# A change to a kernel

A Trainium2 kernel in raw Bass. Each change is traced through the code before it is run; then its result is given, and at the end why.

## The inputs

From the reference program:

~~~python
kernel_name = 'mk_macaron_d2_jaxref_r8_249a4c'
~~~

The reference program's inputs, by name, type and shape:

~~~text
L0_attn_x: float32 [2, 1024, 128]
L0_attn_W_qkv: float32 [384, 128]
L0_attn_W_out: float32 [128, 128]
L0_attn_b_out: float32 [128]
L0_ffn_Wqkv: float32 [6, 128, 3072]
L0_ffn_q_scale: float32 [6, 64]
L0_ffn_k_scale: float32 [6, 64]
L0_ffn_Wo: float32 [6, 1024, 128]
L0_ffn_ln_g: float32 [6, 128]
L0_ffn_ln_b: float32 [6, 128]
L0_ffn_W1: float32 [6, 128, 682]
L0_ffn_b1: float32 [6, 682]
L0_ffn_W2: float32 [6, 341, 128]
L0_ffn_b2: float32 [6, 128]
L1_attn_w_q: float32 [128, 128]
L1_attn_w_k: float32 [128, 128]
L1_attn_w_v: float32 [128, 128]
L1_attn_w_o: float32 [128, 128]
L1_attn_b_o: float32 [128]
L1_attn_ln_g: float32 [128]
L1_attn_ln_b: float32 [128]
L1_ffn_w_router: float32 [8, 128]
L1_ffn_w_fc: float32 [8, 64, 128]
L1_ffn_w_proj: float32 [8, 128, 64]
~~~

## The kernel

This version passes the check below. Parts that the changes do not touch are left out, as marked.

~~~python
from contextlib import ExitStack
import concourse.bass as bass
from concourse import mybir
ALU = mybir.AluOpType
ACT = mybir.ActivationFunctionType
AX = mybir.AxisListType
F32 = mybir.dt.float32
F32R = mybir.dt.float32r
BF16 = mybir.dt.bfloat16
I32 = mybir.dt.int32
P = 128
D = 128
HALF = D // 2
BATCH = 2
SEQ = 1024
TPB = SEQ // P
TILES = BATCH * TPB
DEPTH = 6
HEADS = 16
DH = 64
RH = DH // 2
WIN = 32
INNER = HEADS * DH
BLK = P // WIN
NWIN = 2 * WIN
DI = int(D * 4 * 2 / 3)
FC = [(0, P), (P, P), (2 * P, DI - 2 * P)]
LAST = DI - 2 * P
SLOTS = 20
NEG = -1e35
LN_EPS = 1e-5
LIN_EPS = 1e-6
PAIRS = HEADS // 2
NT = DEPTH * TILES
NG = NT // 4
NE = 8
EH = 64
H2 = 16
DK = D // H2
GQ = 4
NKB = SEQ // P
def slot(t):
    return t + 1 + (t >> 3)
STAGES = [("macaron", 0), ("linear", 0), ("macaron", 1), ("experts", 0), ("attention", 0), ("experts", 1)]
PARTS = dict(projected=4, squared=4, turned=4, v_projected=2, v_kept=2, qk_turned=4, qk_kept=4, added=2, summed=2,
             qk_rotated=2, p_turned=2, pT_kept=2, aT_kept=2, unit_gate=3, unit_up=3, gelu=3, gated=3)
FIRST_STEP, STEPS = -3, NT + 10
NEWTON = 6
MAGIC = 1597463007.0
class Counts:
    def __init__(self, macaron):
        self.macaron = macaron
    def part(self, n, name, i=0):
        return PARTS.get(name, 1) * (self.macaron * NT + n) + i + 1
    def group(self, g, name, i=0):
        return PARTS.get(name, 1) * (self.macaron * NG + g) + i + 1
    def step(self, s):
        return self.macaron * STEPS + s - FIRST_STEP + 1
    def paired(self, n):
        return 96 * (self.macaron * NT + n + 1)
    def shifted(self, n):
        return 32 * (self.macaron * NT // 2 + n // 2 + 1)
    def masked(self, n):
        return self.macaron * (NT - 1) + n
    def mixed(self, s):
        return self.macaron * (NT + 7) + s - FIRST_STEP + 1
def build(nc, x_in, W, const, maskc, out):
    with ExitStack() as ctx:
        def sb(name, shape, dt=F32):
            return ctx.enter_context(nc.sbuf_tensor(name, shape, dt))
        sems = {}
        def sem(name):
            if name not in sems:
                sems[name] = ctx.enter_context(nc.semaphore(name))
            return sems[name]
        psum = ctx.enter_context(nc.psum_tensor("psum", [P, 8, 512], F32))
        bank = [psum[:, i, :] for i in range(8)]
        X = sb("X", [P, SLOTS, D])
        Y = sb("Y", [P, TILES, D])
# ... lines 80 to 82 left out
        identb = sb("identb", [P, P], BF16)
        mask = sb("mask", [P, NWIN], BF16)
        maskf = sb("maskf", [P, 2, NWIN])
        half = sb("half", [P, 32])
        eps = sb("eps", [P, TILES])
# ... lines 88 to 103 left out
        rt = sb("rt", [P, 33])
        qT = sb("qT", [P, PAIRS, P])
        kT = sb("kT", [P, 2, PAIRS, P])
        V = [sb(f"V{i}", [P, 2, PAIRS, DH]) for i in range(3)]
        Vs = sb("Vs", [P, 2, PAIRS, DH])
        scratch = sb("scratch", [P, 3, INNER])
        prob = scratch[:, 0, :]
        pT = scratch[:, 1, :].rearrange("p (h q) -> p h q", h=PAIRS)
        xnT = scratch[:, 2, :].rearrange("p (g t) -> p g t", g=2)
        nmax = sb("nmax", [P, HEADS])
        den = sb("den", [P, HEADS])
        rden = sb("rden", [P, HEADS])
        aT = sb("aT", [P, PAIRS, P])
        zs = sb("zs", [P, 2, HALF])
        zn = sb("zn", [P, D])
        off = sb("off", [P, 1])
        st6 = sb("st6", [P, 2, 6])
        mv = sb("mv", [P, 2])
        gel = sb("gel", [P, 3, 512])
        gT = sb("gT", [P, 3, 512])
        def flat(buf):
            names = "abcde"[0:len(buf.shape) - 1]
            return buf if len(names) == 1 else buf.rearrange("p %s -> p (%s)" % (" ".join(names), " ".join(names)))
        raw_w = flat(turn1[:, :, :, :, :]).rearrange("p (m d) -> p m d", d=P)
        raw_r = zn
        masks = flat(turn2[:, :, :, :, :])[:, 0:2 * NWIN]
        sel = flat(turn2[:, :, :, :, :])[0:NE, 1024:1024 + 4 * P].rearrange("p (a b) -> p a b", a=4)
        quarter = flat(turn2[:, :, :, :, :])[:, 256:256 + P]
        LOADS = 16 * 19
        stt = sb("stt", [P, TILES, 6])
        mva = sb("mva", [P, TILES + 2, 2])
        rstda = sb("rstda", [P, TILES])
        wT = sb("wT", [P, 16, P])
        wrT = sb("wrT", [P, NE])
        bias = sb("bias", [P, D])
        at_bias = w1[0][:, 0:3 * D].rearrange("p (a f) -> p a f", f=D)
        kvT = sb("kvT", [P, D])
        mixk = sb("mixk", [P, D + 1])
        ones = sb("ones", [P, 1])
        zden = sb("zden", [P, 4, 2])
        selb = sb("selb", [NE, 4, P], BF16)
        erank = sb("erank", [P, NE])
        lmax = sb("lmax", [P, 4])
        cand = sb("cand", [P, 4, NE])
        onehot = sb("onehot", [P, 4, NE])
        onehotT = w1[1][0:NE, 0:2 * P].bitcast(BF16).rearrange("p (a t) -> p a t", t=P)
        stackc = sb("stackc", [P, 4])
        qst = [sb(f"qst{i}", [P, SEQ], F32R) for i in range(2)]
        kst = [sb(f"kst{i}", [P, SEQ], F32R) for i in range(2)]
        mrow = [sb(f"mrow{i}", [P, 512], F32R) for i in range(2)]
        onesr = sb("onesr", [P, P], F32R)
        orec = sb("orec", [P, 4, GQ])
        phase = sem("phase_done")
        def finish_phase(eng, n):
            eng.drain().then_inc(phase, 1)
            eng.wait_ge(phase, 4 * n)
        def finish_phase_dve(dve, n):
            finish_phase(dve, n)
            dve.memset(spare[:, :], 0.0)
        END = len(STAGES) + 2
        def bc(ap, n):
            return ap.unsqueeze(2).broadcast_to([ap.shape[0], ap.shape[1], n])
        def sync_program(sp):
            ld = sem("const_loaded")
            sp.dma_start(ident[:, :], const[:, 0:128]).then_inc(ld, 16)
            sp.dma_start(rope[:, :, :, :].rearrange("p a t d -> p (a t d)"),
                         const[:, 384:384 + 4 * TPB * DH]).then_inc(ld, 16)
            xv = x_in.rearrange("b (s p) f -> p (b s) f", p=P)
            sp.dma_start(X[:, 1:TPB + 1, :], xv[:, 0:TPB, :]).then_inc(ld, 16)
            sp.dma_start(X[:, TPB + 2:2 * TPB + 2, :], xv[:, TPB:, :]).then_inc(ld, 16)
            sp.dma_start(masks, maskc[:, 0:2 * NWIN]).then_inc(ld, 16)
            for i, (name, m) in enumerate((("L0_attn_W_qkv", 3), ("L0_attn_W_out", 1), ("L1_attn_w_q", 1),
                                           ("L1_attn_w_k", 1), ("L1_attn_w_v", 1), ("L1_attn_w_o", 1))):
                at = [0, 3, 4, 5, 6, 7][i]
                sp.dma_start(raw_w[:, at:at + m, :], W[name].rearrange("(m p) d -> p m d", p=P)).then_inc(ld, 16)
            sp.dma_start(raw_w[:, 8:12, :], W["L1_ffn_w_fc"].rearrange("(m e) h d -> (e h) m d", m=4)).then_inc(ld, 16)
            sp.dma_start(raw_w[:, 12:16, :].rearrange("p m (e h) -> p (m e) h", e=2),
                         W["L1_ffn_w_proj"].rearrange("e d h -> d e h")).then_inc(ld, 16)
            sp.dma_start(raw_r[0:NE, :], W["L1_ffn_w_router"]).then_inc(ld, 16)
            sp.dma_start(bias[:, :], W["L0_attn_b_out"].partition_broadcast(P)).then_inc(ld, 16)
            sp.dma_start(erank[:, :], maskc[:, 2 * NWIN:2 * NWIN + NE]).then_inc(ld, 16)
            sp.dma_start(stackc[:, :], maskc[:, 2 * NWIN + NE:2 * NWIN + NE + 4]).then_inc(ld, 16)
            sp.dma_start(sel[:, :, :].rearrange("p a b -> p (a b)"),
                         maskc[0:NE, 2 * NWIN + NE + 4:2 * NWIN + NE + 4 + 4 * P]).then_inc(ld, 16)
            sp.dma_start(quarter, const[:, 384 + 4 * TPB * DH:384 + 4 * TPB * DH + P]).then_inc(ld, 16)
            for layer in range(2):
                load_attention_weights(sp, layer)
                load_unit_weights(sp, layer)
            for c in range(2):
                at = Counts(c)
                pair_values(sp, at, 0)
                for n in range(NT):
                    if on(n + 1):
                        pair_values(sp, at, n + 1)
                    shift_tile(sp, at, n)
                    layer, tile = DEPTH * c + n // TILES, n % TILES
                    if tile == TILES - 1 and layer < 2 * DEPTH - 2:
                        load_attention_weights(sp, layer + 2)
                    if tile == 8 and 1 <= layer <= 2 * DEPTH - 2:
                        before = Counts((layer - 1) // DEPTH)
                        sp.wait_ge(sem("unit_out"), before.group((layer - 1) % DEPTH * 4 + 3, "unit_out"))
                        load_unit_weights(sp, layer + 1)
            sp.wait_ge(sem("unit_out"), Counts(1).group(NG - 5, "unit_out"))
            for i, name in enumerate(("L1_attn_b_o", "L1_attn_ln_g", "L1_attn_ln_b")):
                sp.dma_start(at_bias[:, i, :], W[name].partition_broadcast(P)).then_inc(sem("late_loaded"), 16)
# ... lines 209 to 213 left out
        def shift_tile(sp, at, n):
            y, z = Y[:, n % TILES, HALF:D], zs[:, n % 2, :]
            sp.wait_ge(sem("attn_added"), at.part(n, "attn_added"))
            if n >= 2:
                sp.wait_ge(sem("unit_normed"), at.part(n - 2, "unit_normed"))
            sp.dma_start(z[1:P, :], y[0:P - 1, :]).then_inc(sem("shifted%d" % (n % 2)), 16)
            row = zero_row if n % TPB == 0 else Y[P - 1:P, n % TILES - 1, HALF:D]
            sp.dma_start(z[0:1, :], row).then_inc(sem("shifted%d" % (n % 2)), 16)
        def pair_values(sp, at, n):
            to, done = Vs, sem("values_paired")
            sp.wait_ge(sem("v_kept"), at.part(n, "v_kept", 1))
            if n or at.macaron:
                sp.wait_ge(sem("attended"), at.part(n - 1, "attended"))
            for e in range(2):
                even, odd = DH * e, DH * e + WIN
                sp.dma_start(to[even:even + WIN, :, :, :], V[n % 3][even:even + WIN, :, :, :]).then_inc(done, 16)
                sp.dma_start(to[odd:odd + WIN, 1, :, :], V[n % 3][odd:odd + WIN, 0, :, :]).then_inc(done, 16)
                back = V[(n if starts_batch(n) else n - 1) % 3]
                sp.dma_start(to[odd:odd + WIN, 0, :, :], back[odd:odd + WIN, 1, :, :]).then_inc(done, 16)
        zero_row = const[1:2, 384 + 4 * TPB * DH:384 + 4 * TPB * DH + HALF]
        AW = 11
        def load_attention_weights(sp, layer):
            i, s, of = layer % 2, sem("attn_weights%d" % (layer % 2)), layer % DEPTH
            sp.dma_start(wqkv[i][:, :], W["Wqkv"][of, :, :]).then_inc(s, 16)
            rows = W["Wo"][of, :, :].rearrange("(x i e d) f -> x e d i f", x=2, i=4, e=2)
            for e in range(2):
                for x in range(2):
                    r0 = DH * (e ^ x)
                    sp.dma_start(wo[i][r0:r0 + DH, 4 * e:4 * e + 4, :], rows[x, e, :, :, :]).then_inc(s, 16)
            for w, name in enumerate(("q_scale", "k_scale")):
                f = W[name][of, :]
# ... lines 245 to 247 left out
        UW = 12
        def load_unit_weights(sp, layer):
            i, s, of = layer % 2, sem("unit_weights%d" % (layer % 2)), layer % DEPTH
            sp.dma_start(w1[i][:, :], W["W1"][of, :, :]).then_inc(s, 16)
            sp.dma_start(w2[i][:, 0:2, :], W["W2"][of, 0:2 * P, :].rearrange("(c p) f -> p c f", p=P)).then_inc(s, 16)
            sp.dma_start(w2[i][0:LAST, 2, :], W["W2"][of, 2 * P:DI, :]).then_inc(s, 16)
            sp.dma_start(w2[i][LAST:LAST + 1, 2, :], W["b2"][of:of + 1, :]).then_inc(s, 16)
            sp.dma_start(lng[:, i:i + 1], W["ln_g"][of, :].unsqueeze(1)).then_inc(s, 16)
            sp.dma_start(lnb[:, i:i + 1], W["ln_b"][of, :].unsqueeze(1)).then_inc(s, 16)
            for h in range(2):
                for j, (c0, m) in enumerate(FC):
                    sp.dma_start(b1[0:m, i, 3 * h + j:3 * h + j + 1],
                                 W["b1"][of, h * DI + c0:h * DI + c0 + m].unsqueeze(1)).then_inc(s, 16)
        S_BANK, PT_BANK = (0, 1), (0, 1)
        QK_BANK, V_BANK, GATE_BANK, UP_BANK = (2, 3, 4, 2), (3, 4), (2, 3, 4), (2, 3, 4)
        OUT_BANK, TURN_BANK, WO_BANK, MIX_BANK, UNIT_BANK = (5, 6), (7, 5, 6, 7), 5, 6, 7
        ZN_AT = P
        def on(n):
            return 0 <= n < NT
        def starts_batch(n):
            return n % TPB == 0
        def gate_group(s):
            return (s - 8) // 4 if s % 4 == 0 and 0 <= (s - 8) // 4 < NG else None
        def up_group(s):
            return gate_group(s - 1)
        def out_group(s):
            return gate_group(s - 2)
        def two_blocks(block, back):
            rows, cols = list(block.ap)
            return bass.AP(block.tensor, block.offset, [rows, [back, 2], cols])
        def macaron_pe(pe, c):
            at = Counts(c)
            part, mixed = at.part, at.mixed
            emptied = {}
            def refill(b, *by):
                for name, count in emptied.get(b, []):
                    pe.wait_ge(sem(name), count)
                emptied[b] = by
            def project_qk(n, q):
                b = QK_BANK[q]
                refill(b, ("turned", part(n, "turned", q)))
                w, a = q // 2, q % 2
                w0 = INNER * w + RH * a
                pe.matmul(bank[b][:, :], xT[:, n // TPB % 2, bass.ts(n % TPB, P)],
                          wqkv[n // TILES % 2][:, INNER * w:INNER * w + INNER].rearrange(
                              "p (h a d) -> p h a d", a=2, d=RH)[:, :, a, :],
                          start=True, stop=True).then_inc(sem("projected"), 1)
            def project_v(n, i):
                b = V_BANK[i]
                refill(b, ("v_kept", part(n, "v_kept", i)))
                t0 = P * (n % TPB) + 64 * i
                wv = wqkv[n // TILES % 2][:, 2 * INNER:3 * INNER].rearrange("p (h e d) -> p h e d", e=2, d=DH)
                for e in range(2):
                    mm = pe.matmul(bank[b][DH * e:DH * e + DH, :], xT[:, n // TPB % 2, t0:t0 + 64], wv[:, :, e, :],
                                   start=True, stop=True, skip_group_check=True)
                mm.then_inc(sem("v_projected"), 1)
            def turn_qk(n, i):
                w = i // 2
                b = TURN_BANK[i]
                refill(b, ("qk_kept", part(n, "qk_kept", i)))
                pe.wait_ge(sem("qk_rotated"), part(n, "qk_rotated", w))
                for j in range(4):
                    p = 4 * (i % 2) + j
                    mm = pe.transpose(bank[b][:, P * j:P * j + P], qkr[:, w, P * p:P * p + P], ident[:, :])
                mm.then_inc(sem("qk_turned"), 1)
            def scores(n):
                if n:
                    pe.wait_ge(sem("masked"), at.masked(n))
                pe.wait_ge(sem("qk_kept"), part(n, "qk_kept", 3))
                for e in range(0 if n else 2):
                    pe.matmul(bank[S_BANK[e]][:, :].rearrange("p (h k) -> p h k", h=PAIRS), identb[:, :],
                              mask[:, :].unsqueeze(1).broadcast_to([P, PAIRS, NWIN]),
                              start=True, stop=False, skip_group_check=True)
                for p in range(PAIRS):
                    for w in range(BLK):
                        for e in range(2):
                            r0 = DH * e
                            out = bank[S_BANK[e]][WIN * w:WIN * w + WIN, NWIN * p:NWIN * p + NWIN]
                            q = qT[r0:r0 + DH, p, WIN * w:WIN * w + WIN]
                            k = kT[r0:r0 + DH, n % 2, p, :]
                            if w % 2:
                                keys = k[:, WIN * (w - 1):WIN * (w + 1)]
                            elif w == 0 and starts_batch(n):
                                out, keys = out[:, 0:WIN], k[:, 0:WIN]
                            else:
                                back = -WIN if w else (1 - 2 * (n % 2)) * PAIRS * P + P - WIN
                                keys = two_blocks(k[:, WIN * w:WIN * w + WIN], back)
                            mm = pe.matmul(out, q, keys, start=False, stop=True, skip_group_check=True)
                mm.then_inc(sem("scores"), 1)
            def attend(n, half):
                for i in (2 * half, 2 * half + 1):
                    for w in range(BLK):
                        for x in range(2):
                            for e in range(2):
                                p, r0, o0 = 4 * x + i, DH * e, DH * (e ^ x)
                                v = V[n % 3] if w % 2 else Vs
                                rows = WIN if w == 0 and starts_batch(n) else NWIN
                                mm = pe.matmul(bank[OUT_BANK[e]][o0:o0 + DH, P * i + WIN * w:P * i + WIN * w + WIN],
                                               v[r0:r0 + rows, w // 2, p, :],
                                               pT[r0:r0 + rows, p, WIN * w:WIN * w + WIN],
                                               start=True, stop=True, skip_group_check=True)
                if half:
                    mm.then_inc(sem("attended"), 1)
            def turn_p(n, i):
                b = PT_BANK[i]
                if i == 0:
                    pe.wait_ge(sem("normalised"), part(n, "normalised"))
                for j in range(4):
                    p = 4 * i + j
                    mm = pe.matmul(bank[b][:, P * j:P * j + P], prob[:, P * p:P * p + P], ident[:, :], start=(j == 0),
                                   stop=True, is_transpose=True, skip_group_check=True)
                mm.then_inc(sem("p_turned"), 1)
            def project_out(n):
                refill(WO_BANK, ("attn_added", part(n, "attn_added")))
                pe.wait_ge(sem("aT_kept"), part(n, "aT_kept", 1))
                for p in range(PAIRS):
                    mm = pe.matmul(bank[WO_BANK][:, 0:D], aT[:, p, :], wo[n // TILES % 2][:, p, :], start=(p == 0),
                                   stop=(p == PAIRS - 1))
                mm.then_inc(sem("attn_out"), 1)
            def feed_forward(s):
                g = gate_group(s)
                if g is not None:
                    layer = DEPTH * c + g // 4
                    if g % 4 == 0:
                        pe.wait_ge(sem("unit_weights%d" % (layer % 2)), 16 * UW * (layer // 2 + 1))
                    pe.wait_ge(sem("xnT_kept"), part(4 * g + 3, "xnT_kept"))
                    for i, (c0, m) in enumerate(FC):
                        refill(GATE_BANK[i], ("gelu", at.group(g, "gelu", i)))
                        pe.matmul(bank[GATE_BANK[i]][0:m, :], w1[layer % 2][:, DI + c0:DI + c0 + m], xnT[:, g % 2, :],
                                  start=True, stop=True).then_inc(sem("unit_gate"), 1)
                g = up_group(s)
                if g is not None:
                    layer = DEPTH * c + g // 4
                    for i, (c0, m) in enumerate(FC):
                        refill(UP_BANK[i], ("gated", at.group(g, "gated", i)))
                        pe.matmul(bank[UP_BANK[i]][0:m, :], w1[layer % 2][:, c0:c0 + m], xnT[:, g % 2, :],
                                  start=True, stop=True).then_inc(sem("unit_up"), 1)
                g = out_group(s)
                if g is not None:
                    layer = DEPTH * c + g // 4
                    refill(UNIT_BANK, ("unit_added", at.group(g, "unit_added")))
                    for i in range(3):
                        m = P if i < 2 else LAST + 1
                        pe.wait_ge(sem("gated"), at.group(g, "gated", i))
                        for q in range(4):
                            mm = pe.matmul(bank[UNIT_BANK][:, P * q:P * q + P], gT[0:m, i, P * q:P * q + P],
                                           w2[layer % 2][0:m, i, :], start=(i == 0 and q == 0), stop=(i == 2),
                                           skip_group_check=True)
                    mm.then_inc(sem("unit_out"), 1)
            def step(s):
                x, u, k, t, o, v, z = s + 3, s + 2, s + 1, s, s - 1, s - 2, s - 4
                if s >= NT:
                    feed_forward(s)
                if on(t):
                    scores(t)
                if on(u):
                    if u % TILES == 0:
                        layer = DEPTH * c + u // TILES
                        pe.wait_ge(sem("attn_weights%d" % (layer % 2)), 16 * AW * (layer // 2 + 1))
                    pe.wait_ge(sem("xT_kept"), part(u, "xT_kept"))
                    for q in range(3):
                        project_qk(u, q)
                if on(o):
                    pe.wait_ge(sem("pT_kept"), part(o, "pT_kept", 1))
                    pe.wait_ge(sem("v_kept"), part(o, "v_kept", 1))
                    pe.wait_ge(sem("values_paired"), at.paired(o))
                    for i in range(2):
                        refill(OUT_BANK[i], ("aT_kept", part(o, "aT_kept", i)))
                    attend(o, 0)
                if on(k):
                    turn_qk(k, 0)
                if on(o):
                    attend(o, 1)
                if on(u):
                    project_qk(u, 3)
                if on(k):
                    project_v(k, 0)
                    turn_qk(k, 1)
                    turn_qk(k, 2)
                    project_v(k, 1)
                    turn_qk(k, 3)
                if on(t):
                    turn_p(t, 0)
                    turn_p(t, 1)
                if on(o):
                    project_out(o)
                if on(x) or on(z):
                    b = MIX_BANK
                    filled = []
                    if on(x):
                        filled.append(("xT_kept", part(x, "xT_kept")))
                    if on(z):
                        filled.append(("xnT_kept", part(z, "xnT_kept")))
                    refill(b, *filled)
                    if on(x):
                        if x >= TILES:
                            pe.wait_ge(sem("unit_added"), at.group((x - TILES) // 4, "unit_added"))
                        mm = pe.transpose(bank[b][:, 0:P], Y[:, x % TILES, :], ident[:, :])
                    if on(z):
                        pe.wait_ge(sem("unit_normed"), part(z, "unit_normed"))
                        mm = pe.transpose(bank[b][:, ZN_AT:ZN_AT + P], zn[:, :], ident[:, :])
                    mm.then_inc(sem("mixed"), 1)
                if s < NT:
                    feed_forward(s)
            for s in range(FIRST_STEP, FIRST_STEP + STEPS):
                step(s)
        def four(b):
            return bank[b][:, :].rearrange("p (a b) -> p a b", a=4)
        def macaron_act(act, c):
            at = Counts(c)
            part, mixed = at.part, at.mixed
            def square(n, q):
                act.wait_ge(sem("projected"), part(n, "projected", q))
                if q % 2 == 0 and on(n - 1):
                    act.wait_ge(sem("summed"), part(n - 1, "summed", q // 2))
                act.activation(sq[:, q // 2, q % 2, :, :], bank[QK_BANK[q]][:, :].rearrange("p (h d) -> p h d", d=RH),
                               ACT.Square).then_inc(sem("squared"), 1)
            def keep_qk(n, i):
                act.wait_ge(sem("qk_turned"), part(n, "qk_turned", i))
                if i == 0 and on(n - 1):
                    act.wait_ge(sem("scores"), part(n - 1, "scores"))
                h0 = 4 * (i % 2)
                dst = qT[:, h0:h0 + 4, :] if i < 2 else kT[:, n % 2, h0:h0 + 4, :]
                act.activation(dst, four(TURN_BANK[i]), ACT.Copy).then_inc(sem("qk_kept"), 1)
            def keep_v(n, i):
                act.wait_ge(sem("v_projected"), part(n, "v_projected", i))
                act.activation(V[n % 3][:, i, :, :], bank[V_BANK[i]][:, :].rearrange("p (h d) -> p h d", d=DH),
                               ACT.Copy).then_inc(sem("v_kept"), 1)
            def feed_forward(s):
                g = gate_group(s)
                if g is not None:
                    lay = (DEPTH * c + g // 4) % 2
                    for i, (c0, m) in enumerate(FC):
                        act.wait_ge(sem("unit_gate"), at.group(g, "unit_gate", i))
                        act.activation(gel[0:m, i, :], bank[GATE_BANK[i]][0:m, :], ACT.Gelu,
                                       bias=b1[0:m, lay, 3 + i:4 + i]).then_inc(sem("gelu"), 1)
            def step(s):
                x, u, k, t, o, v, z = s + 3, s + 2, s + 1, s, s - 1, s - 2, s - 4
                if s >= NT:
                    feed_forward(s)
                if on(u):
                    square(u, 0)
                    square(u, 1)
                if on(t):
                    act.wait_ge(sem("centred"), part(t, "centred"))
                    act.activation(prob[:, :], prob[:, :], ACT.Exp).then_inc(sem("exp_done"), 1)
                if on(u):
                    square(u, 2)
                if on(k):
                    keep_qk(k, 0)
                if on(z):
                    act.wait_ge(sem("unit_offset"), part(z, "unit_offset"))
                    if on(z - 1):
                        act.wait_ge(sem("mixed"), mixed(s - 1))
                    act.activation(zn[:, 0:HALF], Y[:, z % TILES, 0:HALF], ACT.Identity, bias=off[:, :],
                                   scale=rn[:, 32:33])
                    act.activation(zn[:, HALF:D], zs[:, z % 2, :], ACT.Identity, bias=off[:, :],
                                   scale=rn[:, 32:33]).then_inc(sem("unit_normed"), 1)
                if on(o):
                    act.wait_ge(sem("attended"), part(o, "attended"))
                    for i in range(2):
                        act.activation(aT[:, 4 * i:4 * i + 4, :], four(OUT_BANK[i]), ACT.Copy).then_inc(
                            sem("aT_kept"), 1)
                if on(u):
                    square(u, 3)
                if on(k):
                    keep_v(k, 0)
                    keep_qk(k, 1)
                    keep_qk(k, 2)
                    keep_v(k, 1)
                    keep_qk(k, 3)
                if on(t):
                    for i in range(2):
                        act.wait_ge(sem("p_turned"), part(t, "p_turned", i))
                        act.activation(pT[:, 4 * i:4 * i + 4, :], four(PT_BANK[i]), ACT.Copy).then_inc(
                            sem("pT_kept"), 1)
                if on(t) and on(t + 1):
                    act.wait_ge(sem("pT_kept"), part(t, "pT_kept", 1))
                    both = psum[:, S_BANK[0]:S_BANK[0] + 2, :].rearrange("p a b -> p (a b)")
                    act.activation(both.rearrange("p (h k) -> p h k", k=NWIN),
                                   maskf[:, int(starts_batch(t + 1)), :].unsqueeze(1).broadcast_to([P, HEADS, NWIN]),
                                   ACT.Copy).then_inc(sem("masked"), 1)
                if on(x) or on(z):
# ... lines 531 to 536 left out
                if on(z):
# ... lines 538 to 541 left out
                    act.activation(xnT[:, z // 4 % 2, P * (z % 4):P * (z % 4) + P], bank[MIX_BANK][:, ZN_AT:ZN_AT + P],
                                   ACT.Identity, bias=lnb[:, lay:lay + 1], scale=lng[:, lay:lay + 1]).then_inc(
                        sem("xnT_kept"), 1)
                if s < NT:
                    feed_forward(s)
            for s in range(FIRST_STEP, FIRST_STEP + STEPS):
                step(s)
        def macaron_dve(dve, c):
            at = Counts(c)
            part, mixed = at.part, at.mixed
            def rotate(n, q):
                w, a = q // 2, q % 2
                dve.wait_ge(sem("squared"), part(n, "squared", q))
                if on(n - 1) and a == 0:
                    dve.wait_ge(sem("qk_rotated"), part(n - 1, "qk_rotated", w))
                if q == 0:
# ... lines 558 to 584 left out
            def lengths(n, w):
                dve.wait_ge(sem("squared"), part(n, "squared", 2 * w + 1))
                dve.tensor_reduce(ss[:, 16 * w:16 * w + 16], sq[:, w, :, :, :].rearrange("p a h d -> p h a d"),
                                  AX.XY, ALU.add).then_inc(sem("summed"), 1)
            def feed_forward(s):
# ... lines 590 to 598 left out
                if g is not None:
                    dve.wait_ge(sem("unit_out"), at.group(g, "unit_out"))
                    y4 = Y[:, 4 * (g % 4):4 * (g % 4) + 4, :]
                    dve.tensor_tensor(y4, four(UNIT_BANK), y4, ALU.add).then_inc(sem("unit_added"), 1)
                    if g >= NG - 4:
                        dve.wait_ge(sem("unit_added"), at.group(g, "unit_added"))
                        t0 = 4 * (g % 4)
# ... lines 606 to 609 left out
            def step(s):
                u, t, o, v, z = s + 2, s, s - 1, s - 3, s - 4
                if s >= NT:
                    feed_forward(s)
                if on(t):
                    dve.wait_ge(sem("scores"), part(t, "scores"))
                    both = psum[:, S_BANK[0]:S_BANK[0] + 2, :].rearrange("p a b -> p (a b)")
                    dve.tensor_reduce(nmax[:, :], both.rearrange("p (h k) -> p h k", k=NWIN), AX.X, ALU.max,
                                      negate=True).then_inc(sem("maxima"), 1)
                    dve.wait_ge(sem("maxima"), part(t, "maxima"))
                    if on(t - 1):
                        dve.wait_ge(sem("p_turned"), part(t - 1, "p_turned", 1))
                    dve.tensor_tensor(prob[:, :].rearrange("p (h e k) -> p e h k", e=2, k=NWIN),
                                      both.rearrange("p (e h k) -> p e h k", e=2, k=NWIN),
                                      nmax[:, :].rearrange("p (e h) -> p e h", e=2).unsqueeze(3).broadcast_to(
                                          [P, 2, PAIRS, NWIN]), ALU.add).then_inc(sem("centred"), 1)
                if on(v):
                    dve.wait_ge(sem("shifted%d" % (v % 2)), at.shifted(v))
# ... lines 628 to 636 left out
                if on(t):
                    dve.wait_ge(sem("exp_done"), part(t, "exp_done"))
                    dve.tensor_reduce(den[:, :], prob[:, :].rearrange("p (h k) -> p h k", k=NWIN), AX.X,
                                      ALU.add).then_inc(sem("totals"), 1)
                    dve.wait_ge(sem("totals"), part(t, "totals"))
# ... lines 642 to 668 left out
                if on(o):
                    dve.wait_ge(sem("attn_out"), part(o, "attn_out"))
                    dve.tensor_tensor(Y[:, o % TILES, :], bank[WO_BANK][:, 0:D], Y[:, o % TILES, :],
                                      ALU.add).then_inc(sem("attn_added"), 1)
                if s < NT:
                    feed_forward(s)
            for s in range(FIRST_STEP, FIRST_STEP + STEPS):
                step(s)
        def macaron_pool(pool, c):
            at = Counts(c)
            part, mixed = at.part, at.mixed
            def scale(n, w):
                r = rn[:, 16 * w:16 * w + 16]
                pool.wait_ge(sem("added"), part(n, "added", w))
                if on(n - 1):
                    pool.wait_ge(sem("qk_turned"), part(n - 1, "qk_turned", 2 * w + 1))
                pool.tensor_tensor(qkr[:, w, :].rearrange("p (h a d) -> p a h d", a=2, d=RH), turn1[:, w, :, :, :],
                                   r.unsqueeze(1).unsqueeze(3).broadcast_to([P, 2, HEADS, RH]),
                                   ALU.mult).then_inc(sem("qk_rotated"), 1)
            def scale_ropes(n):
                layer = DEPTH * c + n // TILES
                if n % TILES == 0:
                    pool.wait_ge(sem("attn_weights%d" % (layer % 2)), 16 * AW * (layer // 2 + 1))
                if on(n - 2):
                    pool.wait_ge(sem("turned"), part(n - 2, "turned", 3))
                pool.tensor_tensor(ropes[n % 2][:, :, :], rope[:, :, n % TPB, :], qks[:, layer % 2, :, :],
                                   ALU.mult).then_inc(sem("ropes_scaled"), 1)
            def add(n, w):
                pool.wait_ge(sem("turned"), part(n, "turned", 2 * w + 1))
                t1 = turn1[:, w, :, :, :].rearrange("p a h d -> p (a h d)")
                pool.tensor_tensor(t1, t1, turn2[:, w, :, :, :].rearrange("p a h d -> p (a h d)"), ALU.add).then_inc(
                    sem("added"), 1)
            def step(s):
                u, k, t, v = s + 2, s + 1, s, s - 3
                if on(k):
                    pool.wait_ge(sem("rnorm"), at.step(s - 1))
                    scale(k, 0)
                    scale(k, 1)
                if on(t):
                    pool.wait_ge(sem("inverted"), part(t, "inverted"))
                    pv = prob[:, :].rearrange("p (h k) -> p h k", k=NWIN)
                    pool.tensor_tensor(pv, pv, bc(rden[:, :], NWIN), ALU.mult).then_inc(sem("normalised"), 1)
                if on(u):
                    add(u, 0)
                    add(u, 1)
                if on(v):
                    pool.wait_ge(sem("rnorm"), at.step(s))
                    if on(v - 1):
                        pool.wait_ge(sem("unit_normed"), part(v - 1, "unit_normed"))
                    pool.tensor_scalar(off[:, :], mv[:, 0:1], rn[:, 32:33], -1.0, ALU.mult, ALU.mult).then_inc(
                        sem("unit_offset"), 1)
                if on(u + 1):
                    scale_ropes(u + 1)
            for s in range(FIRST_STEP, FIRST_STEP + STEPS):
                step(s)
        def tile_stats(dve, tiles):
            for t in tiles:
                dve.bn_stats(stt[:, t, :], X[:, slot(t), :]).then_inc(sem("x_stats"), 1)
        def stats_dve(dve, n, tiles):
            tile_stats(dve, tiles)
            dve.wait_ge(sem("x_stats"), TILES * n)
            for t in range(TILES):
                dve.bn_aggr(mva[:, t, :], stt[:, t, :]).then_inc(sem("x_moments"), 1)
        def stats_pool(pool, n):
            pool.wait_ge(sem("x_moments"), TILES * n)
            pool.tensor_tensor(rstda[:, :], mva[:, 0:TILES, 1], eps[:, :], ALU.add).then_inc(sem("x_var"), 1)
            pool.wait_ge(sem("x_var"), n)
            pool.tensor_tensor(rstda[:, :], rstda[:, :], half[:, 0:TILES], ALU.pow).then_inc(sem("x_rstd"), 1)
        def norm_dve(dve, n):
            dve.wait_ge(sem("x_rstd"), n)
            for t in range(TILES):
                dve.tensor_scalar(Y[:, t, :], X[:, slot(t), :], mva[:, t, 0:1], rstda[:, t:t + 1], ALU.subtract,
                                  ALU.mult)
        def norm_tiles_dve(dve, out8, batch, done):
            for i in range(TPB):
                t = TPB * batch + i
                dve.tensor_scalar(out8[:, i, :], X[:, bass.ds((TPB + 1) * batch + 1 + i, 1), :].rearrange(
                    "p a f -> p (a f)"),
                    mva[:, bass.ds(t, 1), 0:1].rearrange("p a b -> p (a b)"), rstda[:, bass.ds(t, 1)],
                    ALU.subtract, ALU.mult).then_inc(sem(done), 1)
        stage8 = aT
        yT8 = qT
        def turn8_pe(pe, name, n8, n):
            for h in range(2):
                pe.wait_ge(sem(name + "_normed"), n8)
                for i in range(4):
                    mm = pe.transpose(bank[h][:, P * i:P * i + P], stage8[:, 4 * h + i, :], ident[:, :])
                mm.then_inc(sem(name + "_turned%d" % h), 1)
        def turn8_act(act, name, n):
            for h in range(2):
                act.wait_ge(sem(name + "_turned%d" % h), n)
                act.activation(yT8[:, 4 * h:4 * h + 4, :], bank[h][:, :].rearrange("p (a b) -> p a b", a=4),
                               ACT.Copy).then_inc(sem(name + "_yT%d" % h), 1)
        def flat8(buf):
            return buf[:, :, :].rearrange("p a b -> p (a b)")
# ... lines 764 to 766 left out
        def linear_pe(pe):
            with pe.Fori(0, BATCH) as b:
# ... lines 769 to 785 left out
                for i in range(TPB):
                    mm = pe.matmul(bank[1][:, 0:1], lin_k[:, i, :], ones[:, :], start=(i == 0),
                                   stop=(i == TPB - 1))
                mm.then_inc(sem("lin_ksum"), 1)
# ... lines 790 to 798 left out
        def linear_act(act):
            with act.Fori(0, BATCH) as b:
                turn8_act(act, "lin", b + 1)
# ... lines 802 to 842 left out
        EG = TILES // 4
        def experts_pe(pe, c):
            def route(j):
                n = EG * c + j + 1
                pe.wait_ge(sem("ex_normed"), 4 * n)
                for i in range(4):
                    mm = pe.transpose(bank[0][:, P * i:P * i + P], ex_y[n % 2][:, i, :], ident[:, :])
                mm.then_inc(sem("ex_turned"), 1)
                pe.wait_ge(sem("ex_yT"), n)
                for i in range(4):
                    mm = pe.matmul(bank[1][:, NE * i:NE * i + NE], ex_yT[n % 2][:, i, :], wrT[:, :], start=True,
                                   stop=True)
                mm.then_inc(sem("ex_logits"), 1)
            def widen(j, m):
                n = EG * c + j + 1
                k = 4 * (n - 1) + m
                if k >= 2:
                    pe.wait_ge(sem("ex_leaky"), k - 1)
                pe.matmul(bank[3 + m % 2][:, :], wT[:, 8 + m, :], ex_yT[n % 2].rearrange("p a b -> p (a b)"),
                          start=True, stop=True).then_inc(sem("ex_fc"), 1)
            def choose(j):
                n = EG * c + j + 1
                pe.wait_ge(sem("ex_onehot"), n)
                for i in range(4):
                    mm = pe.transpose(bank[2][0:NE, P * i:P * i + P], onehot[:, i, :], ident[:, :])
                mm.then_inc(sem("ex_onehot_turned"), 1)
                pe.wait_ge(sem("ex_onehotT"), n)
            def spread(j, m):
                n = EG * c + j + 1
                k = 4 * (n - 1) + m
                if k >= 2:
                    pe.wait_ge(sem("ex_gated"), k - 1)
                pe.matmul(bank[5 + m % 2][:, :], selb[:, m, :], onehotT[:, :, :].rearrange("p a b -> p (a b)"),
                          start=True, stop=True).then_inc(sem("ex_gate"), 1)
            def narrow(j):
                n = EG * c + j + 1
                if n > 1:
                    pe.wait_ge(sem("ex_added"), n - 1)
                for m in range(4):
                    pe.wait_ge(sem("ex_gated"), 4 * (n - 1) + m + 1)
                    for i in range(4):
                        mm = pe.matmul(bank[7][:, P * i:P * i + P], ex_g2[n % 2][:, m, P * i:P * i + P],
                                       wT[:, 12 + m, :], start=(m == 0 and i == 0), stop=(m == 3),
                                       skip_group_check=True)
                mm.then_inc(sem("ex_out"), 1)
# ... lines 888 to 903 left out
            def keep(j):
                n = EG * c + j + 1
                act.wait_ge(sem("ex_turned"), n)
                act.activation(ex_yT[n % 2], bank[0][:, :].rearrange("p (a b) -> p a b", a=4), ACT.Copy).then_inc(
                    sem("ex_yT"), 1)
            def halve(j, m):
                n = EG * c + j + 1
                k = 4 * (n - 1) + m
                act.wait_ge(sem("ex_fc"), k + 1)
                if k >= 4:
                    act.wait_ge(sem("ex_squared"), k - 3)
                act.activation(ex_l[:, m, :], bank[3 + m % 2][:, :], ACT.Copy, scale=0.5).then_inc(
                    sem("ex_halved"), 1)
            def square(j):
                n = EG * c + j + 1
                for m in range(4):
                    if m % 2 == 0:
                        halve(j, m)
                        halve(j, m + 1)
                    act.wait_ge(sem("ex_leaky"), 4 * (n - 1) + m + 1)
                    if n > 2:
                        act.wait_ge(sem("ex_gated"), 4 * (n - 3) + m + 1)
                    act.activation(ex_h2[n % 2][:, m, :], ex_l[:, m, :], ACT.Square).then_inc(sem("ex_squared"), 1)
# ... lines 927 to 940 left out
            def norm(j):
                n = EG * c + j + 1
                if n > 2:
                    dve.wait_ge(sem("ex_turned"), n - 2)
                for i in range(4):
                    t = 4 * j + i
                    dve.tensor_scalar(ex_y[n % 2][:, i, :], X[:, slot(t), :], mva[:, t, 0:1], rstda[:, t:t + 1],
                                      ALU.subtract, ALU.mult).then_inc(sem("ex_normed"), 1)
# ... lines 949 to 968 left out
            def leak(j, m):
                n = EG * c + j + 1
                k = 4 * (n - 1) + m
                dve.wait_ge(sem("ex_halved"), k + 1)
                dve.tensor_tensor(ex_l[:, m, :], bank[3 + m % 2][:, :], ex_l[:, m, :], ALU.max).then_inc(
                    sem("ex_leaky"), 1)
            def gate(j, m):
                n = EG * c + j + 1
                k = 4 * (n - 1) + m
                dve.wait_ge(sem("ex_squared"), k + 1)
                dve.wait_ge(sem("ex_gate"), k + 1)
                if n > 2:
                    dve.wait_ge(sem("ex_out"), n - 2)
                dve.tensor_tensor(ex_g2[n % 2][:, m, :], bank[5 + m % 2][:, :], ex_h2[n % 2][:, m, :],
                                  ALU.mult).then_inc(sem("ex_gated"), 1)
# ... lines 984 to 1005 left out
        GROUPS, SECTIONS = BATCH * H2 // GQ, 2 * BATCH * H2 // GQ
        LEAD, KEPT = 20, 12
# ... lines 1008 to 1023 left out
        def section(i):
            return i // 8, i // 2 % 4, i % 2
        def proj_fill(j):
            if j < -LEAD:
                i = j + LEAD + 4
                return 0, i // 2, i % 2
            n, i = divmod(j + 38, 32)
            return (n, i // 2, i % 2) if 0 < n < GROUPS and i < 4 else None
        def stack_step(j):
            n, i = divmod(j + 34, 32)
            if 0 < n < GROUPS and i in (0, 2, 6, 8):
                return n, (0, 2, 6, 8).index(i)
            return None
        def max_section(j):
            n = (j + 3) // 16
            return n if (j + 3) % 16 == 0 and 0 <= n < SECTIONS else None
        def keep_section(j):
            n = (j - 18) // 16
            return n if (j - 18) % 16 == 0 and 0 <= n < SECTIONS else None
        def out_section(j):
            return keep_section(j - 2)
        def weighed(j):
            w = (j - 3) // 2
            return w if (j - 3) % 2 == 0 and 0 <= w < 8 * SECTIONS else None
        def exp_tiles(j):
            return (2 * j, 2 * j + 1) if 0 <= j < 16 * SECTIONS else ()
        def max_unit(j):
            return j + LEAD if 0 <= j + LEAD < 16 * SECTIONS else None
        RING_OF, fills = {}, 0
        for j in SLOTS2:
# ... lines 1054 to 1060 left out
            def refill(b, name, count):
                if b in emptied:
                    pe.wait_ge(sem(emptied[b][0]), emptied[b][1])
                emptied[b] = (name, count)
# ... lines 1065 to 1080 left out
            def project(n, w, h):
                b, g = n // 4, n % 4
                r = RING_OF["proj", (n, w, h)]
                refill(r, "at_raw", 4 * n + 2 * w + h + 1)
                pe.matmul(bank[r][:, :], at_w[:, 512 * w + P * g:512 * w + P * g + P],
                          at_yT[:, SEQ * b + 512 * h:SEQ * b + 512 * h + 512], start=True, stop=True).then_inc(
                    sem("at_proj"), 1)
            def scores2(u):
                n, t, r = u // 32, u // 4 % 8, u % 4
                if u % 32 == 0:
                    pe.wait_ge(sem("at_stacked"), 2 * n + 2)
                if u >= 2:
                    pe.wait_ge(sem("at_maxed"), u - 1)
                for h in range(2):
                    mm = pe.matmul(bank[S2_BANK[u % 2] + h][:, :], qst[n % 2][32 * r:32 * r + 32, P * t:P * t + P],
                                   kst[n % 2][32 * r:32 * r + 32, 512 * h:512 * h + 512], start=True, stop=True)
                mm.then_inc(sem("at_scores"), 1)
            def turn_max(i):
                r = RING_OF["max", i]
                refill(r, "at_m", i + 1)
                pe.wait_ge(sem("at_maxed"), 16 * i + 16)
                for j in range(4):
                    mm = pe.transpose(bank[r][:, P * j:P * j + P], at_max[:, i % 2, P * j:P * j + P], ident[:, :])
                mm.then_inc(sem("at_m_turned"), 1)
            def scores_by_key(v):
                i, kb, r = v // 32, v % 32 // 4, v % 4
                n, qh = i // 2, i % 2
                b = RING_OF["st", v]
                refill(b, "at_exp", v + 1)
                if v % 32 == 0:
                    pe.wait_ge(sem("at_m"), i + 1)
                pe.matmul(bank[b][:, :], kst[n % 2][32 * r:32 * r + 32, P * kb:P * kb + P],
                          qst[n % 2][32 * r:32 * r + 32, 512 * qh:512 * qh + 512], start=True, stop=False)
                pe.matmul(bank[b][:, :], onesr[32 * r:32 * r + 32, :], mrow[i % 2][32 * r:32 * r + 32, :],
                          start=False, stop=True).then_inc(sem("at_st"), 1)
            def weigh(w):
                i, kb = w // 8, w % 8
                b, g, _ = section(i)
                pe.wait_ge(sem("at_exp"), 4 * w + 4)
                if kb == 0:
                    pe.wait_ge(sem("at_o_kept"), i + 1)
                for r in range(GQ):
                    mm = pe.matmul(bank[O_BANK][32 * r:32 * r + DK + 1, :], at_v[:, NKB * b + kb, GQ * g + r, :],
                                   at_pT[(4 * w + r) % KEPT], start=(kb == 0), stop=(kb == NKB - 1),
                                   skip_group_check=True)
                mm.then_inc(sem("at_weighed"), 1)
            def turn_out(i):
                r = RING_OF["out", i]
                refill(r, "at_o", i + 1)
                pe.wait_ge(sem("at_o_kept"), i + 2)
                for j in range(4):
                    mm = pe.transpose(bank[r][:, P * j:P * j + P], at_oT[i % 2][:, P * j:P * j + P], ident[:, :])
                mm.then_inc(sem("at_o_turned"), 1)
# ... lines 1134 to 1161 left out
        def attention2_act(act):
# ... lines 1163 to 1165 left out
            def keep_raw(n, w, h):
                act.wait_ge(sem("at_proj"), 4 * n + 2 * w + h + 1)
                if n and h == 0:
                    act.wait_ge(sem("at_stacked"), 2 * (n - 1) + w + 1)
                act.activation(at_raw[:, w, 512 * h:512 * h + 512], bank[RING_OF["proj", (n, w, h)]][:, :], ACT.Copy,
                               scale=(float(DK) ** -0.5, 1.0)[w]).then_inc(sem("at_raw"), 1)
            for j in SLOTS2:
# ... lines 1173 to 1185 left out
                for v in exp_tiles(j):
                    act.wait_ge(sem("at_st"), v + 1)
                    if v >= KEPT and v % 4 == 0:
                        act.wait_ge(sem("at_weighed"), (v - KEPT) // 4 + 1)
                    act.activation(at_pT[v % KEPT], bank[RING_OF["st", v]][:, :], ACT.Exp).then_inc(
                        sem("at_exp"), 1)
            for i in range(4):
# ... lines 1193 to 1195 left out
        def attention2_dve(dve):
# ... lines 1197 to 1213 left out
            def round_high(n, w):
                dve.wait_ge(sem("at_raw"), 4 * n + 2 * w + 2)
                if n:
                    dve.wait_ge(sem("at_stacked"), 2 * (n - 1) + w + 1)
                dve.tensor_copy(hi[w], at_raw[:, w, :]).then_inc(sem("at_high"), 1)
            def stack(n, w):
                dve.wait_ge(sem("at_parts"), 2 * (2 * n + w) + 2)
                if n >= 2 and w == 0:
                    dve.wait_ge(sem("at_exp"), 64 * (n - 1))
                    dve.wait_ge(sem("at_maxed"), 32 * (n - 1))
                dve.tensor_tensor((qst, kst)[w][n % 2][:, :], at_raw[:, w, :], at_low[w], ALU.add).then_inc(
                    sem("at_stacked"), 1)
# ... lines 1226 to 1229 left out
            for j in SLOTS2:
# ... lines 1231 to 1234 left out
                if u is not None:
                    i, c, b = u // 16, P * (u // 4 % 4) + 32 * (u % 4), S2_BANK[u % 2]
                    dve.wait_ge(sem("at_scores"), u + 1)
                    if u % 16 == 0 and i >= 2:
                        dve.wait_ge(sem("at_m_turned"), i - 1)
                    dve.tensor_reduce(at_max[:, i % 2, c:c + 1], psum[:, b:b + 2, :].rearrange("p a b -> p (a b)"),
# ... lines 1241 to 1288 left out
            def split(n, w):
                pool.wait_ge(sem("at_high"), 2 * n + w + 1)
                pool.tensor_scalar(at_low[w], hi[w].bitcast(F32), stackc[:, 2 * w + 1:2 * w + 2], 0.0, ALU.mult,
                                   ALU.add).then_inc(sem("at_parts"), 1)
                pool.tensor_scalar(at_raw[:, w, :], at_raw[:, w, :], stackc[:, 2 * w:2 * w + 1], 0.0, ALU.mult,
                                   ALU.add).then_inc(sem("at_parts"), 1)
# ... lines 1295 to 1303 left out
        def _(sp):
            sync_program(sp)
# ... lines 1306 to 1377 left out
        def _(pool):
            finish_phase(pool, 1)
            for i, (kind, c) in enumerate(STAGES):
                stats_pool(pool, i + 1)
                finish_phase(pool, i + 2)
                if kind == "macaron":
                    macaron_pool(pool, c)
                elif kind == "attention":
                    attention2_pool(pool)
            finish_phase(pool, END)
_INS = ['L0_attn_x', 'L0_attn_W_qkv', 'L0_attn_W_out', 'L0_attn_b_out', 'L0_ffn_Wqkv', 'L0_ffn_q_scale',
# ... lines 1389 to 1428 left out
def kernel(**inputs):
# ... lines 1430 to 1439 left out
    for name, a in named.items():
        arrays[f"in_{name}_dram"] = a
        args[name] = nc.dram_tensor(f"in_{name}_dram", a.shape, _mybir.dt.from_np(a.dtype), kind="ExternalInput").ap()
    o = nc.dram_tensor("out_0_dram", (BATCH, SEQ, D), _mybir.dt.float32, kind="ExternalOutput").ap()
    W = {k.replace("L0_ffn_", ""): v for k, v in args.items() if k.startswith("L0_ffn_")}
# ... lines 1445 to 1449 left out
~~~

## The check

Each version is built for the chip and then run in the instruction-level simulator with its race detector on. The run must end, and the outputs must be finite and agree with the reference within bounds. A version can fail by a data race, a semaphore race, a deadlock, NaN or inf, wrong values, a read of memory that it has not written, or a refusal by the build. The simulator fills memory that was never written with NaN and refuses most reads of bytes that still belong to an earlier tile.

## Change 1, to the kernel above

~~~diff
--- before.py
+++ after.py
@@ -140,6 +140,7 @@
         kvT = sb("kvT", [P, D])
         mixk = sb("mixk", [P, D + 1])
         ones = sb("ones", [P, 1])
+        warm = sb("warm", [P, 2])
         zden = sb("zden", [P, 4, 2])
         selb = sb("selb", [NE, 4, P], BF16)
         erank = sb("erank", [P, NE])
@@ -341,10 +342,9 @@
                             for e in range(2):
                                 p, r0, o0 = 4 * x + i, DH * e, DH * (e ^ x)
                                 v = V[n % 3] if w % 2 else Vs
-                                rows = WIN if w == 0 and starts_batch(n) else NWIN
                                 mm = pe.matmul(bank[OUT_BANK[e]][o0:o0 + DH, P * i + WIN * w:P * i + WIN * w + WIN],
-                                               v[r0:r0 + rows, w // 2, p, :],
-                                               pT[r0:r0 + rows, p, WIN * w:WIN * w + WIN],
+                                               v[r0:r0 + NWIN, w // 2, p, :],
+                                               pT[r0:r0 + NWIN, p, WIN * w:WIN * w + WIN],
                                                start=True, stop=True, skip_group_check=True)
                 if half:
                     mm.then_inc(sem("attended"), 1)
@@ -481,6 +481,9 @@
                         act.wait_ge(sem("unit_gate"), at.group(g, "unit_gate", i))
                         act.activation(gel[0:m, i, :], bank[GATE_BANK[i]][0:m, :], ACT.Gelu,
                                        bias=b1[0:m, lay, 3 + i:4 + i]).then_inc(sem("gelu"), 1)
+                    if s < NT:
+                        act.activation(warm[:, g % 2:g % 2 + 1], ones[:, :], ACT.Exp).then_inc(sem("exp_table"), 1)
+                        act.wait_ge(sem("exp_table"), (NG - 1) * c + g + 1)
             def step(s):
                 x, u, k, t, o, v, z = s + 3, s + 2, s + 1, s, s - 1, s - 2, s - 4
                 if s >= NT:
~~~

### Trace

1. The diff, hunk by hunk.
- Hunk 1 adds the SBUF tensor `warm`, [128, 2] fp32.
- Hunk 2 drops `rows` in `attend`. The matmul always reads 64 rows of `Vs` or `V[n % 3]` and of `pT`, into `OUT_BANK` 5 and 6. Only `w == 0` with `starts_batch(n)` differs.
- Hunk 3 adds to `feed_forward` of `macaron_act` an Exp from `ones` into `warm[:, g % 2]`, an increment of the new semaphore `exp_table`, and a wait on it.

2. Hunk 1 costs 8 bytes per partition. Several allocations are left out, so no total can be formed.

3. Hunk 2, values. For w = 0, `v` is `Vs`, index 0, rows r0 to r0+63. Are rows r0+32 to r0+63 written for n = 0? `pair_values` writes `to[odd:odd + WIN, 0, :, :]` from `back[odd:odd + WIN, 1, :, :]`, and `back` is `V[n % 3]` when `starts_batch(n)`. `keep_v(0, 1)` writes all 128 partitions of `V[0][:, 1]`, and the DMA queue waits for `v_kept` at part(0, 1) = 2. TensorE waits for `values_paired` at `paired(0)` = 96, six DMAs of 16. For n = 8 the source is `V[2]` and the wait is 864. For n = 88 the source is `V[1]`. The rows are written, finite and ordered.

4. Hunk 2, overwrite of `Vs`. `pair_values(n+1)` waits for `attended` at part(n), raised by the last matmul of `attend(n, 1)`. The Trainium skill, PSUM — Partial Sum Buffer, states that matmuls complete in program order, so this wait covers the longer reads too.

5. Hunk 2, probabilities. Are the extra `pT` rows zero? At a batch start `scores` writes only `out[:, 0:WIN]` for w = 0. Columns 32 to 63 keep the mask: `mask` through the identity matmul for n = 0, and `maskf[:, 1, :]` for n = 8. Max, Exp and the `den` sum already run over all 64 columns. In the passing code these entries therefore add nothing to `den`, which fits `NEG = -1e35` giving an exponential of 0. The constants are built in left-out lines. `turn_p` and the `pT_kept` copies write all 128 partitions of `pT`, and step waits for part(o, 1). Zero times a finite value leaves the output as before. A 64-row operand at partition 0 or 64 fits the array.

6. Hunk 3, counts. NG = 24 and NT = 96. The gate of g falls at s = 8 + 4g, so g = 0 is s = 8, g = 21 is s = 92, g = 22 is s = 96 and g = 23 is s = 100. The condition `s < NT` holds for g = 0 to 21, which gives 22 increments per macaron.

7. The wait uses `(NG - 1) * c + g + 1`, a stride of 23, against 22 from step 6. As a check on g = 22: 4·22 + 8 = 96 and `96 < 96` is false, so 22 stands. For c = 0 the waits run 1 to 22 and each is met by the Exp before it. For c = 1, g = 0, the semaphore goes from 22 to 23 and the wait asks for 24. Only ScalarE increments `exp_table`, and its next increment lies behind this wait. If execution reaches this point, it stops for ever.

8. Hunk 3, the input `ones`. Who writes it before c = 0, s = 8? The only other printed use is the read in `linear_pe`, the stage after macaron 0. The writer is in left-out lines: `linear_dve`, `shape_constants` and the engine programs. The printed lines do not say whether it is set in the first phase or in the linear stage. If it is set only later, the Exp reads unwritten memory in macaron 0, long before step 7. If it is set in the first phase, `finish_phase` orders it. The verdict cannot rest on this point.

9. Writes to `warm`. Column g % 2 is rewritten at g + 2, and the wait after each write has seen that write complete. Nothing reads `warm`. The neighbours are the three Gelu activations before it and `square(u, 0)` after it, and neither shares bytes with it. Both operands are fp32 in SBUF, which ScalarE may read and write. No wait is removed by any hunk.

10. Weighing. Hunk 2 closes on the `back = V[...]` line and the mask. The possible unwritten read of `ones` would come first but depends on unseen lines. The miscount of step 7 follows from printed lines and holds on every schedule. ScalarE should stall at the first gate group of macaron 1, with `exp_table` at 23 against 24, and the other engines should then starve on its semaphores. The forecast is a deadlock.

Verdict before the run: it deadlocks (chance of passing: 3 in 100).

### Result

The version deadlocked.

~~~text
DeadlockException: Deadlock detected!
simulate(): machine quiescent with 20 timeline(s) still parked — deadlock:
  Core 0: ACT waits for an instruction of its own.
  The program has branches, so an instruction said to be still to come may never run.
  Core 0: ACT is stuck at I-50740 (EventSemaphore, just before kernel.py:463): exp_table (Sem193) is 23 and must be >= 24. ACT I-50913 (Activation, kernel.py:485) would add 1, but comes 105 instructions after this wait, on the same engine; 20 more instructions would add to it.
  Core 0: SP is stuck at I-1497 (DMACopy, kernel.py:220): unit_normed (Sem112) is 101 and must be >= 102. ACT I-50755 (Activation, kernel.py:507) would add 1, but comes 10 instructions after I-50740, where ACT is stuck; 90 more instructions would add to it.
  Core 0: PL is stuck at I-72077 (TensorTensor, kernel.py:713): inverted (Sem206) is 105 and
~~~

## Trying a fix

Step 7 found it: the stride of 23 in `(NG - 1) * c + g + 1` asks for 24 at c = 1, g = 0, where the message has `exp_table` at 23. The 22 increments of step 6 call for `NG - 2`; SP and the Pool engine, still parked, fit its step 10.

~~~diff
--- before.py
+++ after.py
@@ -484,5 +484,5 @@
                     if s < NT:
                         act.activation(warm[:, g % 2:g % 2 + 1], ones[:, :], ACT.Exp).then_inc(sem("exp_table"), 1)
-                        act.wait_ge(sem("exp_table"), (NG - 1) * c + g + 1)
+                        act.wait_ge(sem("exp_table"), (NG - 2) * c + g + 1)
             def step(s):
                 x, u, k, t, o, v, z = s + 3, s + 2, s + 1, s, s - 1, s - 2, s - 4
~~~

With a stride of 22, macaron 0 waits for 1 to 22 and macaron 1 for 23 to 44, each met by the Exp just before it. The run already passed macaron 0, so an unwritten `ones` would likely have been reported there. Left over are the end values of the longer `attend` reads, where masked probabilities should be zero, and races that the deadlock could have kept from being seen. Chance of passing: 91 in 100.

The patched version passed the check.

The run confirms the stride of 22 and shows no second fault; the patched version was not run on a chip. The patch cures the fault, since each wait is now met by the Exp before it. It gives up no part of the change. Another place to mend is the condition: without `if s < NT` the stride would be NG, at the price of Exps after the last tile. No run tested the 64-row reads or `warm` alone.

## Why change 1 failed

The rule comes from the code: for a wait to count the same increments in each macaron, its per-macaron stride must equal the increments that one macaron makes. A larger stride can ask for a count that never comes; a smaller one does not deadlock, but it can let the wait pass early. Before the change `exp_table` did not exist. `masked` keeps the rule in the printed code: it has the stride `NT - 1` because its copy runs only where `on(t) and on(t + 1)`.

A chip would hang too (not run): the count cannot be reached, and the Trainium skill, Debugging Trainium Hangs, lists unsatisfiable semaphore waits as a cause of hangs.

The trace in hindsight. Steps 6 and 7 decided it, and both hold.

Step 8 left the writer of `ones` open, since it is in left-out lines. The patched version has the same read, so the check does not object to it; where `ones` is written remains unprinted. Step 5 inferred from `NEG` and unprinted constants that the extra `pT` rows are zero. The patched version keeps the 64-row reads of `attend`, so the simulator's outputs agree with the reference there, within its bounds. Step 2 formed no space total, and the build accepted `warm`.

To carry over. When a change adds a semaphore increment under a condition such as `s < NT` in code that runs once per stage, count the trips the condition admits and compare that count with the stride in the wait. Test the first wait of the second stage, because the stride is multiplied by zero in the first.
